# A change to a kernel

A Trainium2 kernel in raw Bass. Each change is traced through the code before it is run; then its result is given, and at the end why.

## The inputs

From the reference program:

~~~python
kernel_name = 'mk_adaln_ffn_d2_seqx_r8_5cb313'
~~~

The reference program's inputs, by name, type and shape:

~~~text
x: float32 [8, 128, 512]
itok_B_2_6: int32 [8]
condB_coeff: float32 [8]
mask_Bx4096x4096_ik1: int32 [8, 512, 512]
L0_cond_W_gate: float32 [1376, 512]
L0_cond_W_up: float32 [1376, 512]
L0_cond_W_down: float32 [512, 1376]
L0_cond_A_gate: float32 [1, 16, 16, 512]
L0_cond_B_gate: float32 [1, 16, 1376, 16]
L0_cond_A_up: float32 [1, 16, 16, 512]
L0_cond_B_up: float32 [1, 16, 1376, 16]
L0_cond_A_down: float32 [1, 16, 16, 1376]
L0_cond_B_down: float32 [1, 16, 512, 16]
L0_ffn_lora_A: float32 [8, 16, 512]
L0_ffn_lora_B: float32 [8, 512, 16]
L0_ffn_W: float32 [512, 512]
L0_ffn_bias: float32 [512]
L0_ffn_lora_weights: float32 [8]
L1_cond_W: float32 [512, 512]
L1_cond_b: float32 [512]
L1_ffn_A: float32 [64, 16, 512]
L1_ffn_B: float32 [64, 512, 16]
L1_ffn_Wr: float32 [64, 512]
~~~

## The kernel

This version passes the check below. Parts that the changes do not touch are left out, as marked.

~~~python
from contextlib import ExitStack
import numpy as np
import concourse.bass as bass
from concourse import mybir
F32 = mybir.dt.float32
F32R = mybir.dt.float32r
I32 = mybir.dt.int32
ALU = mybir.AluOpType
ACT = mybir.ActivationFunctionType
AX_X = mybir.AxisListType.X
P = 128
BATCH, SEQ, D = 8, 128, 512
T = BATCH * SEQ
KD = D // P
HALF = T // 2
PAIR = 2 * SEQ
NPAIR = BATCH // 2
F = 1376
FT = -(-F // P)
FPAD = FT * P
RANK = 16
ADAPTERS = 16
LORA_SCALE = 0.5
FFN_SCALE = 2.0
MOE_SCALE = 2.0
EXPERTS = 64
TOPK = 16
JT = EXPERTS * RANK // P
PREP = 5
DVE_SPLITS = 4
WC_RAW = 4
W0_AFTER = ((0, 1), (2,), (3,), ())
NEG = -3.0e38
WARM_UP = 10
AD_LOADS_AFTER = 3
AD_SPLITS_AFTER = (5, 6, 7, 8)
KB = 1024
AM_SLOTS = 4
H_ORDER = [(j + dj, s) for j in range(0, JT, AM_SLOTS) for s in range(2) for dj in range(AM_SLOTS)]
HALF_TAIL = len(H_ORDER) - AM_SLOTS
def build(nc, x_t, itok, itok_rows, row_base, coeff, mask_w, w_gu, w_dn, a_gu, a_dn, b_gu, b_dn,
          lora_a, lora_b, lora_w, w0_t, bias0, w1_t, bias1, wr_t, a_moe, b_moe, consts, out):
    with ExitStack() as ctx:
        base = -(-nc.sbuf_base // 32) * 32
        def sem(name):
            return ctx.enter_context(nc.semaphore(name))
        def at(name, shape, dtype, offset):
            return nc.alloc_sbuf_tensor_at(name, shape, dtype, offset=base + offset)
        R_CONST = 0
        R_X = R_CONST + 11 * KB // 4
        R_U = R_X + 32 * KB
        R_T = R_U + 40 * KB
        R_S = R_T + 8 * KB
        R_AD = R_S + 4 * KB
        R_ACT = R_AD + 32 * KB
        assert base + R_ACT + 88 * KB <= nc.sbuf_usable_end
        const_sb = at("const_sb", [P, 448], F32, R_CONST)
        block_mask = const_sb[:, 0:PAIR]
# ... lines 59 to 71 left out
        itok_first = at("itok_first", [P, NPAIR], I32, small + 544)
        row_sb = at("row_sb", [P, FT, NPAIR], I32, small + 576)
        row_of = at("row_of", [P, FT, NPAIR], I32, small + 768)
        def slots(name, shape, dtype, offset):
            return [at(f"{name}{u}", shape, dtype, R_U + 20 * KB * u + offset) for u in range(2)]
        x_hl = at("x_hl", [P, 2, KD, T], F32R, R_X)
        w_hl = slots("w_hl", [P, 2, 2, KD, P], F32R, 0)
        w_raw = slots("w_raw", [P, 2, KD, P], F32, 8 * KB)
        b_raw = slots("b_raw", [P, NPAIR, 2, P], F32, 12 * KB)
        b_st = slots("b_st", [P, NPAIR, 2, P], F32R, 16 * KB)
        t_st = at("t_st", [P, NPAIR, 2, PAIR], F32R, R_T)
        glu = at("glu", [P, 2, HALF], F32, R_S)
        act = at("act", [P, FT * 2 * T], F32R, R_ACT)
        st = R_ACT + 40 * KB
# ... lines 86 to 88 left out
        t_raw = at("t_raw", [P, NPAIR, PAIR], F32, st + 28 * KB)
# ... lines 90 to 127 left out
        hg = [at(f"hg{n}", [P, 2, 2, T], F32R, place) for n, place in enumerate(
            (R_X + 16 * KB, R_ACT, R_ACT + 16 * KB, R_ACT + 32 * KB))]
        bm_raw = at("bm_raw", [P, 2, JT, P], F32, R_U + 32 * KB)
        bm_hl = at("bm_hl", [P, 2, 2, JT, P], F32R, R_AD + 16 * KB)
        ps = ctx.enter_context(nc.psum_tensor("ps", [P, 8, 512], F32))
        dma_itok, dma_const, dma_small = sem("dma_itok"), sem("dma_const"), sem("dma_small")
        dma_w_first = [[sem(f"dma_w_first{u}_{k}") for k in range(KD)] for u in range(2)]
        dma_rows, row_step = sem("dma_rows"), sem("row_step")
        warm_set = sem("warm_set")
        dma_x0 = [sem(f"dma_x0_{k}") for k in range(KD)]
        dma_x1 = [sem(f"dma_x1_{k}") for k in range(KD)]
        dma_w = [sem(f"dma_w{u}") for u in range(2)]
        dma_b = [sem(f"dma_b{u}") for u in range(2)]
# ... lines 141 to 150 left out
        w_hi, w_lo, b_hi, b_lo = sem("w_hi"), sem("w_lo"), sem("b_hi"), sem("b_lo")
        a_hi, a_lo = sem("a_hi"), sem("a_lo")
        t_ready, t_masked, t_hi, t_lo = sem("t_ready"), sem("t_masked"), sem("t_hi"), sem("t_lo")
        gate_ready, up_ready = sem("gate_ready"), sem("up_ready")
        silu_done, glu_done, act_hi, act_lo = sem("silu_done"), sem("glu_done"), sem("act_hi"), sem("act_lo")
# ... lines 156 to 173 left out
        def ranks(b):
            return slice(RANK * (b % 2), RANK * (b % 2) + RANK)
        def a_part(stack, m, h, par):
            return stack[:].rearrange("q (k p) m h r -> q k p m h r", p=NPAIR)[:, :, :, m, h, ranks(par)]
        def a_own(m, par):
            return a_raw[:].rearrange("q (p two) k m r -> q k p two m r", two=2)[:, :, :, par, m]
        block = ctx.enter_context(nc.Block())
        @block.sync
        def _(sp):
            for k in range(KD):
                sp.dma_start(x_raw[:, k, 0:HALF], x_t[:, k, 0:HALF]).then_inc(dma_x0[k], 16)
            for k in range(KD):
                sp.dma_start(w_raw[1][:, :, k], w_gu[1, :, :, k]).then_inc(dma_w_first[1][k], 16)
            for k in range(KD):
                sp.dma_start(x_raw[:, k, HALF:T], x_t[:, k, HALF:T]).then_inc(dma_x1[k], 16)
            sp.wait_ge(dma_itok, 16)
            for b in range(BATCH):
                adapter = sp.value_load(itok_sb[0:1, b:b + 1], min_val=0, max_val=ADAPTERS - 1)
                sp.dma_start(a_raw[:, b].rearrange("q k m r -> q (k m r)"),
                             a_gu[bass.ds(adapter, 1)]).then_inc(dma_a, 16)
            sp.dma_start(const_sb[:], consts).then_inc(dma_const, 16)
            sp.dma_start(bias0_sb[:], bias0).then_inc(dma_small, 16)
            sp.dma_start(lora_w_sb[:], lora_w).then_inc(dma_small, 16)
            sp.dma_start(coeff_sb[:], coeff.partition_broadcast(P)).then_inc(dma_small, 16)
            def load_tile(f, slot):
                for made in (w_hi, w_lo):
                    sp.wait_ge(made, 2 * KD + f - 3)
                sp.dma_start(w_raw[slot][:], w_gu[bass.ds(f, 1)]).then_inc(dma_w[slot], 16)
            with sp.Fori(0, (FT - 3) // 2) as i:
                for u in range(2):
                    load_tile(2 * i + 2 + u, u)
            load_tile(FT - 1, 0)
            sp.wait_ge(up_ready, 2 * FT - 2)
            sp.dma_start(la_raw[:], lora_a).then_inc(dma_lora, 16)
            sp.dma_start(lb_raw[:], lora_b).then_inc(dma_lora, 16)
            sp.dma_start(w0_raw[:], w0_t).then_inc(dma_ffn_w, 16)
            sp.wait_ge(up_ready, 2 * FT)
            for f in range(2):
                sp.dma_start(wd_raw[:, f], w_dn[f]).then_inc(dma_wd[f], 16)
            def load_wd(f):
                sp.wait_ge(wd_hi, f - 1)
                sp.wait_ge(wd_lo, f - 1)
                sp.dma_start(wd_raw[:, f % 2], w_dn[f]).then_inc(dma_wd[f % 2], 16)
            def load_mask(b):
                if b >= WC_RAW:
                    sp.wait_ge(wc_lo, b - WC_RAW + 1)
                    sp.wait_ge(wc_hi, b - WC_RAW + 1)
                elif b == 3:
                    sp.wait_ge(w0_lo, KD)
                    sp.wait_ge(w0_hi, KD)
                sp.dma_start(wc_raw[b % WC_RAW][:].bitcast(I32), mask_w[b]).then_inc(dma_mask[b % WC_RAW], 16)
# ... lines 225 to 248 left out
            def load_am(j):
                if j >= 2:
                    sp.wait_ge(am_hi, j - 1)
                    sp.wait_ge(am_lo, j - 1)
                sp.dma_start(am_raw[:, j % 2], a_moe[j]).then_inc(dma_am[j % 2], 16)
# ... lines 254 to 270 left out
                half = slice(s * HALF, s * HALF + HALF)
                sp.dma_start(out[o, :, half], x2[:, o, half]).then_inc(dma_out, 16)
            sp.wait_ge(dma_out, 16 * 2 * KD)
        @block.gpsimd
        def _(pool):
            for k in range(2, KD):
                pool.dma_start(w_raw[0][:, :, k], w_gu[0, :, :, k]).then_inc(dma_w_first[0][k], 16)
            pool.dma_start(itok_sb[:], itok).then_inc(dma_itok, 16)
            pool.dma_start(itok_own[:], itok_rows).then_inc(dma_rows, 16)
            pool.dma_start(row_sb[:], row_base).then_inc(dma_rows, 16)
            pool.wait_ge(dma_rows, 32)
            nc.gpsimd.tensor_scalar(itok_first[:], itok_own[:], RANK, None, ALU.mult).then_inc(row_step, 1)
            pool.wait_ge(row_step, 1)
            nc.gpsimd.tensor_tensor(row_of[:], row_sb[:], itok_first[:].unsqueeze(1).broadcast_to([P, FT, NPAIR]),
                                    ALU.add).then_inc(row_step, 1)
            pool.wait_ge(row_step, 2)
            def load_b(f):
                for p in range(NPAIR):
                    nc.gpsimd.indirect_dma_start(
                        b_raw[f % 2][:, p].rearrange("q m f -> q (m f)"), None, b_gu,
                        bass.IndirectOffsetOnAxis(ap=row_of[:, f, p:p + 1], axis=0)).then_inc(dma_b[f % 2], 16)
            def load_ad():
                pool.wait_ge(dma_itok, 16)
                for b in range(BATCH):
                    adapter = pool.value_load(itok_sb[0:1, b:b + 1], min_val=0, max_val=ADAPTERS - 1)
                    pool.dma_start(ad_raw[:, b].rearrange("q f r -> q (f r)"),
                                   a_dn[bass.ds(adapter, 1)]).then_inc(dma_ad, 16)
            def split_ad(b):
                own = ad_st[:].rearrange("q (f p) c r -> q f p c r", p=NPAIR)[:, :, b // 2]
                nc.gpsimd.tensor_copy(own[:, :, 0:3, ranks(b)],
                                      ad_raw[:, b].unsqueeze(2).broadcast_to([P, FT, 3, RANK])).then_inc(ad_hi, 1)
                pool.wait_ge(ad_hi, b + 1)
                nc.gpsimd.tensor_tensor(own[:, :, 3, ranks(b)], ad_raw[:, b],
                                        own[:, :, 0, ranks(b)].bitcast(F32), ALU.subtract).then_inc(ad_lo, 1)
            pool.wait_ge(dma_x1[KD - 1], 16)
            load_b(0)
            load_b(1)
            for f in range(2, FT):
                pool.wait_ge(b_hi, f - 1)
                pool.wait_ge(b_lo, 2 * f - 2)
                load_b(f)
                if f == AD_LOADS_AFTER:
                    load_ad()
                if f == AD_SPLITS_AFTER[0]:
                    pool.wait_ge(dma_ad, 16 * BATCH)
                if f in AD_SPLITS_AFTER:
                    for b in range(2):
                        split_ad(2 * AD_SPLITS_AFTER.index(f) + b)
            pool.wait_ge(up_ready, 2 * FT)
            for p in range(NPAIR):
                nc.gpsimd.indirect_dma_start(
                    bd_raw[:, p], None, b_dn,
                    bass.IndirectOffsetOnAxis(ap=row_of[:, 0, p:p + 1], axis=0)).then_inc(dma_bd, 16)
            pool.wait_ge(dma_cond_w, 16)
            for b in range(BATCH):
                pool.wait_ge(wc_formed, b + 1)
                wc = wc_raw[b % WC_RAW]
                nc.gpsimd.tensor_tensor(wc[:], wc[:], w1_raw[:], ALU.add).then_inc(wc_added, 1)
            for b in range(DVE_SPLITS, BATCH):
                pool.wait_ge(wc_hi, b + 1)
                wc, wc_split = wc_raw[b % WC_RAW], wc_hl[b % PREP]
                nc.gpsimd.tensor_tensor(wc_split[:, 1], wc[:], wc_split[:, 0].bitcast(F32),
                                        ALU.subtract).then_inc(wc_lo_late, 1)
            def am_low(j):
                pool.wait_ge(am_hi, j + 1)
                nc.gpsimd.tensor_tensor(am_hl[:, j % AM_SLOTS, 1], am_raw[:, j % 2], am_hl[:, j % AM_SLOTS, 0].bitcast(F32),
                                        ALU.subtract).then_inc(am_lo, 1)
            def bm_low(o):
                pool.wait_ge(bm_hi, o + 1)
                nc.gpsimd.tensor_tensor(bm_hl[:, o % 2, 1], bm_raw[:, o % 2], bm_hl[:, o % 2, 0].bitcast(F32),
                                        ALU.subtract).then_inc(bm_lo, 1)
# ... lines 342 to 346 left out
        def _(act_e):
            def copy(out, in_):
                return nc.scalar.activation(out, in_, ACT.Copy)
            def x_high(k, s):
                if s == 0:
                    act_e.wait_ge(dma_x0[k], 16)
                else:
                    act_e.wait_ge(dma_x1[k], 16)
                half = slice(s * HALF, s * HALF + HALF)
                copy(x_hl[:, 0, k, half], x_raw[:, k, half]).then_inc(x_hi, 1)
            def split_w(f, slot, use):
                act_e.wait_ge(dma_w[slot], 16 * (use - 1))
                if not isinstance(f, int) or f >= 2:
                    act_e.wait_ge(up_ready, 2 * f - 2)
                copy(w_hl[slot][:, 0], w_raw[slot][:]).then_inc(w_hi, 1)
            def split_b(f, slot, use):
                act_e.wait_ge(dma_b[slot], 64 * use)
                copy(b_st[slot][:], b_raw[slot][:]).then_inc(b_hi, 1)
            def split(f, slot, use):
                split_w(f, slot, use)
                split_b(f, slot, use)
            def evacuate(f, bank, first=False):
                for s in range(2):
                    act_e.wait_ge(gate_ready, 2 * f + s + 1)
                    if not first:
                        act_e.wait_ge(act_lo, 2 * f + s - 1)
                    nc.scalar.activation(glu[:, s], ps[:, 4 * bank + 2 * s], ACT.Silu).then_inc(silu_done, 1)
                    act_e.wait_ge(glu_done, 2 * f + s + 1)
                    copy(act[:, bass.ds(f * (2 * T) + s * HALF, HALF)], glu[:, s]).then_inc(act_hi, 1)
            for k in range(2):
                act_e.dma_start(w_raw[0][:, :, k], w_gu[0, :, :, k]).then_inc(dma_w_first[0][k], 16)
            act_e.wait_ge(warm_set, 1)
            nc.scalar.activation(warm[:, P:P + 1], warm[:, 0:1], ACT.Silu)
            def w_first_high(u, k):
                act_e.wait_ge(dma_w_first[u][k], 16)
                copy(w_hl[u][:, 0, :, k], w_raw[u][:, :, k]).then_inc(w_hi, 1)
            for k in range(KD):
                x_high(k, 0)
                w_first_high(0, k)
            for k in range(KD):
                w_first_high(1, k)
            for k in range(KD):
                x_high(k, 1)
            act_e.wait_ge(dma_a, 16 * BATCH)
            for m in range(2):
                for par in range(2):
                    copy(a_part(a_st, m, 0, par), a_own(m, par)).then_inc(a_hi, 1)
            split_b(0, 0, 1)
            for g in range(2):
                two = slice(2 * g, 2 * g + 2)
                act_e.wait_ge(t_masked, 2 * g + 2)
                copy(t_st[0:64, two, 0], t_raw[0:64, two]).then_inc(t_hi, 1)
                copy(t_st[64:128, two, 1], t_raw[64:128, two]).then_inc(t_hi, 1)
                copy(t_st[64:96, two, 0], t_raw[0:32, two]).then_inc(t_hi, 1)
                copy(t_st[0:32, two, 1], t_raw[64:96, two]).then_inc(t_hi, 1)
            split_b(1, 1, 1)
            split(2, 0, 2)
            evacuate(0, 0, first=True)
            evacuate(1, 1)
            with act_e.Fori(0, (FT - 3) // 2) as i:
                for u in range(2):
                    split(2 * i + 3 + u, 1 - u, i + 2 + u)
                    evacuate(2 * i + 2 + u, u)
            act_e.wait_ge(up_ready, 2 * FT - 2)
            act_e.wait_ge(dma_lora, 32)
            copy(la_hl[:, 0], la_raw[:]).then_inc(lora_hi, 1)
            act_e.wait_ge(lb_scaled, 1)
            copy(lb_hl[:, 0], lb_raw[:]).then_inc(lora_hi, 1)
            evacuate(FT - 1, 0)
            def wd_high(f):
                act_e.wait_ge(dma_wd[f % 2], 16 * (f // 2 + 1))
                if f < 2:
                    act_e.wait_ge(up_ready, 2 * FT)
                else:
                    act_e.wait_ge(down_tiles, f - 1)
                copy(wd_hl[:, f % 2, 0], wd_raw[:, f % 2]).then_inc(wd_hi, 1)
            def form(b):
                act_e.wait_ge(dma_mask[b % WC_RAW], 16 * (b // WC_RAW + 1))
                act_e.wait_ge(coeff_done, 2)
                wc = wc_raw[b % WC_RAW]
                nc.scalar.activation(wc[:], wc[:].bitcast(I32), ACT.Identity, bias=coeff_neg[:, b:b + 1],
                                     scale=coeff2[:, b:b + 1]).then_inc(wc_formed, 1)
            def wc_high(b):
                act_e.wait_ge(wc_added, b + 1)
                if b < 3:
                    act_e.wait_ge(down_tiles, 2 * b + 2)
                elif b == 3:
                    act_e.wait_ge(d_ready, 2 * KD)
                elif b == 4:
                    act_e.wait_ge(x2_ready, 2 * KD)
                else:
                    act_e.wait_ge(c_ready, b - PREP + 1)
                copy(wc_hl[b % PREP][:, 0], wc_raw[b % WC_RAW][:]).then_inc(wc_hi, 1)
            def xs_high(b):
                act_e.wait_ge(x2_done, KD if b < BATCH // 2 else 2 * KD)
                if b >= 2:
                    act_e.wait_ge(c_ready, b - 1)
                copy(xs_hl[:, b % 2, 0], x2[:, :, b * SEQ:b * SEQ + SEQ]).then_inc(xs_hi, 1)
            def ct_high(b):
                act_e.wait_ge(ct_ready, b + 1)
                copy(c_hl[:, 0, :, b * SEQ:b * SEQ + SEQ],
                     ps[:, 2 + b % 2].rearrange("p (o t) -> p o t", t=SEQ)).then_inc(ct_hi, 1)
            def am_high(j):
                act_e.wait_ge(dma_am[j % 2], 16 * (j // 2 + 1))
                if j < AM_SLOTS:
                    act_e.wait_ge(c_ready, 5)
                else:
                    act_e.wait_ge(h_ready, H_ORDER.index((j - AM_SLOTS, 1)) + 1)
                copy(am_hl[:, j % AM_SLOTS, 0], am_raw[:, j % 2]).then_inc(am_hi, 1)
            def s_copy(s):
                act_e.wait_ge(s_ready, s + 1)
                copy(s_sb[:], ps[:, 4]).then_inc(s_copied, 1)
            def exponent(s):
                act_e.wait_ge(shifted, s + 1)
                nc.scalar.activation(expo[:], expo[:], ACT.Exp).then_inc(exp_done, 1)
            def gate_copy(s):
                act_e.wait_ge(gate_tr, s + 1)
                copy(gate_x[:, s], ps[:, 6]).then_inc(late_banks_free, 2)
            wd_high(0)
            wd_high(1)
# ... lines 467 to 508 left out
            def hg_high(n):
                j, s = H_ORDER[n]
                act_e.wait_ge(hg_mul, n + 1)
                copy(hg[j // 2][:, j % 2, 0, s * HALF:s * HALF + HALF], hg_raw[:, n % 2]).then_inc(hg_hi, 1)
            def bm_high(o):
                act_e.wait_ge(dma_bm[o % 2], 16 * (o // 2 + 1))
                if o >= 2:
                    act_e.wait_ge(o_ready, 2 * o - 2)
                copy(bm_hl[:, o % 2, 0], bm_raw[:, o % 2]).then_inc(bm_hi, 1)
            s_copy(1)
            gate_copy(0)
# ... lines 520 to 532 left out
        def _(dve):
            def low(out, whole, high):
                return nc.vector.tensor_tensor(out, whole, high.bitcast(F32), ALU.subtract)
            def x_low(k, s):
                n = KD * s + k
                dve.wait_ge(x_hi, n + 1)
                half = slice(s * HALF, s * HALF + HALF)
                low(x_hl[:, 1, k, half], x_raw[:, k, half], x_hl[:, 0, k, half]).then_inc(x_lo, 1)
            def w_low(f, slot):
                dve.wait_ge(w_hi, 2 * KD + f - 1)
                low(w_hl[slot][:, 1], w_raw[slot][:], w_hl[slot][:, 0]).then_inc(w_lo, 1)
            def b_low(f, slot):
                dve.wait_ge(b_hi, f + 1)
                for m, rows in enumerate((slice(64, 96), slice(0, 32))):
                    low(b_st[slot][rows, :, m], b_raw[slot][rows, :, m], b_st[slot][rows, :, m]).then_inc(b_lo, 1)
            def evacuate(f, bank):
                for s in range(2):
                    dve.wait_ge(silu_done, 2 * f + s + 1)
                    dve.wait_ge(up_ready, 2 * f + s + 1)
                    done = nc.vector.tensor_tensor(glu[:, s], glu[:, s], ps[:, 4 * bank + 2 * s + 1], ALU.mult)
                    done.then_inc(glu_done, 1)
                    dve.wait_ge(act_hi, 2 * f + s + 1)
                    low(act[:, bass.ds(f * (2 * T) + T + s * HALF, HALF)], glu[:, s],
                        act[:, bass.ds(f * (2 * T) + s * HALF, HALF)]).then_inc(act_lo, 1)
            nc.vector.memset(warm[:], 0.0).then_inc(warm_set, 1)
            def w_first_low(u, k):
                dve.wait_ge(w_hi, KD * u + k + 1)
                low(w_hl[u][:, 1, :, k], w_raw[u][:, :, k], w_hl[u][:, 0, :, k]).then_inc(w_lo, 1)
            for k in range(KD):
                x_low(k, 0)
                w_first_low(0, k)
            for k in range(KD):
                w_first_low(1, k)
            for k in range(KD):
                x_low(k, 1)
            for m in range(2):
                for par in range(2):
                    dve.wait_ge(a_hi, 2 * m + par + 1)
                    low(a_part(a_st, m, 1, par), a_own(m, par), a_part(a_st, m, 0, par)).then_inc(a_lo, 1)
            b_low(0, 0)
            dve.wait_ge(dma_const, 16)
            def t_mask(p):
                dve.wait_ge(t_ready, p + 1)
                nc.vector.tensor_tensor(t_raw[:, p], ps[:, 6 + p % 2, 0:PAIR], block_mask, ALU.mult).then_inc(t_masked, 1)
            def t_low(g):
                two = slice(2 * g, 2 * g + 2)
                dve.wait_ge(t_hi, 4 * g + 2)
                low(t_st[96:128, two, 0], t_raw[0:32, two], t_st[0:32, two, 0]).then_inc(t_lo, 1)
                low(t_st[32:64, two, 1], t_raw[64:96, two], t_st[64:96, two, 1]).then_inc(t_lo, 1)
            for p in range(NPAIR):
                t_mask(p)
            for g in range(2):
                t_low(g)
            b_low(1, 1)
            w_low(2, 0)
            b_low(2, 0)
            evacuate(0, 0)
            evacuate(1, 1)
            with dve.Fori(0, (FT - 3) // 2) as i:
                for u in range(2):
                    w_low(2 * i + 3 + u, 1 - u)
                    b_low(2 * i + 3 + u, 1 - u)
                    evacuate(2 * i + 2 + u, u)
            dve.wait_ge(dma_small, 48)
            dve.wait_ge(dma_lora, 32)
            nc.vector.tensor_scalar(lb_raw[:], lb_raw[:], lora_w_sb[:, 0:1], FFN_SCALE, ALU.mult,
                                    ALU.mult).then_inc(lb_scaled, 1)
            dve.wait_ge(lora_hi, 1)
            low(la_hl[:, 1], la_raw[:], la_hl[:, 0]).then_inc(lora_lo, 1)
            dve.wait_ge(lora_hi, 2)
            low(lb_hl[:, 1], lb_raw[:], lb_hl[:, 0]).then_inc(lora_lo, 1)
            nc.vector.tensor_scalar(coeff2[:], coeff_sb[:], 2.0, None, ALU.mult).then_inc(coeff_done, 1)
            nc.vector.tensor_scalar(coeff_neg[:], coeff_sb[:], -1.0, None, ALU.mult).then_inc(coeff_done, 1)
            evacuate(FT - 1, 0)
            def wd_low(f):
                dve.wait_ge(wd_hi, f + 1)
                low(wd_hl[:, f % 2, 1], wd_raw[:, f % 2], wd_hl[:, f % 2, 0]).then_inc(wd_lo, 1)
            wd_low(0)
            wd_low(1)
            dve.wait_ge(act_lo, 2 * FT)
            dve.wait_ge(dma_ffn_w, 16)
            for p in range(NPAIR):
                dve.wait_ge(td_ready, p + 1)
                nc.vector.tensor_tensor(td_raw[:, p], ps[:, 4 + p, 0:PAIR], block_mask, ALU.mult).then_inc(td_masked, 1)
                for k in W0_AFTER[p]:
                    dve.wait_ge(w0_ready, k + 1)
                    nc.vector.tensor_tensor(w0_raw[:, k], w0_raw[:, k], ps[:, k % 2], ALU.add).then_inc(w0_sum, 1)
            for p in range(NPAIR):
                dve.wait_ge(td_hi, p + 1)
                low(td_st[32:64, p], td_raw[32:64, p], td_st[32:64, p]).then_inc(td_lo, 1)
            for k in range(KD):
                dve.wait_ge(w0_hi, k + 1)
                low(w0_hl[:, 1, k], w0_raw[:, k], w0_hl[:, 0, k]).then_inc(w0_lo, 1)
            dve.wait_ge(bd_hi, 1)
            low(bd_st[64:96], bd_raw[64:96], bd_st[64:96]).then_inc(bd_lo, 1)
            def x2_add(s):
                dve.wait_ge(dma_x2[s], 16)
                for o in range(KD):
                    half = slice(s * HALF, s * HALF + HALF)
                    dve.wait_ge(x2_ready, KD * s + o + 1)
                    nc.vector.scalar_tensor_tensor(x2[:, o, half], ps[:, 4 * s + o], bias0_sb[:, o:o + 1],
                                                   x2[:, o, half], ALU.add, ALU.add).then_inc(x2_done, 1)
            def wc_low(b):
                dve.wait_ge(wc_hi, b + 1)
                low(wc_hl[b % PREP][:, 1], wc_raw[b % WC_RAW][:], wc_hl[b % PREP][:, 0]).then_inc(wc_lo, 1)
            def xs_low(b):
                dve.wait_ge(xs_hi, b + 1)
                low(xs_hl[:, b % 2, 1], x2[:, :, b * SEQ:b * SEQ + SEQ], xs_hl[:, b % 2, 0]).then_inc(xs_lo, 1)
            def c_bias(b):
                dve.wait_ge(c_ready, b + 1)
                if b >= 2:
                    dve.wait_ge(ct_ready, b - 1)
                nc.vector.tensor_tensor(c_tok[:, b % 2], ps[:, b % 2], bias1_sb[:], ALU.add).then_inc(c_done, 1)
            def ct_low(b):
                dve.wait_ge(ct_hi, b + 1)
                cols = slice(b * SEQ, b * SEQ + SEQ)
                low(c_hl[:, 1, :, cols], ps[:, 2 + b % 2].rearrange("p (o t) -> p o t", t=SEQ),
                    c_hl[:, 0, :, cols]).then_inc(ct_lo, 1)
            steps = [0]
            def step(ins):
                steps[0] += 1
                ins.then_inc(top_step, 1)
                dve.wait_ge(top_step, steps[0])
            def route_first8(s):
                dve.wait_ge(score_ready, s + 1)
                step(nc.vector.tensor_copy(score[:], ps[:, 5, 0:4 * EXPERTS].rearrange("p (t e) -> p t e", t=4)))
                for t in range(4):
                    last = nc.vector.max(top8[:, t, 0], score[:, t])
                step(last)
                nc.vector.tensor_tensor(expo[:], score[:], top8[:, :, 0, 0:1].broadcast_to([P, 4, EXPERTS]),
                                        ALU.subtract).then_inc(shifted, 1)
                for t in range(4):
                    last = nc.vector.match_replace(left1[:, t], top8[:, t, 0], score[:, t], NEG)
                step(last)
            def route_next8():
                for t in range(4):
                    last = nc.vector.max(top8[:, t, 1], left1[:, t])
                step(last)
                for t in range(4):
                    last = nc.vector.match_replace(left2[:, t], top8[:, t, 1], left1[:, t], NEG)
                step(last)
                step(nc.vector.tensor_tensor(left2[:], left2[:], score[:], ALU.not_equal))
            def route_gates(s):
                dve.wait_ge(exp_done, s + 1)
                step(nc.vector.tensor_tensor(left1[:], expo[:], left2[:], ALU.mult))
                step(nc.vector.tensor_reduce(gate_sum[:], left1[:], AX_X, ALU.add))
                step(nc.vector.reciprocal(gate_inv[:], gate_sum[:]))
                if s:
                    dve.wait_ge(gate_tr, s)
                for t in range(4):
                    last = nc.vector.tensor_scalar(
                        gate2[:, t], left1[:, t].unsqueeze(1).broadcast_to([P, 2, EXPERTS]),
                        gate_inv[:, t:t + 1], MOE_SCALE, ALU.mult, ALU.mult)
                last.then_inc(gate_done, 1)
# ... lines 687 to 714 left out
            def hg_gate(n):
                j, s = H_ORDER[n]
                dve.wait_ge(h_ready, n + 1)
                dve.wait_ge(late_banks_free, 2 * (s + 1))
                if n >= 2:
                    dve.wait_ge(hg_hi, n - 1)
                    dve.wait_ge(hg_lo, n - 1)
                nc.vector.tensor_tensor(hg_raw[:, n % 2], ps[:, n % 4], gate_x[:, s],
                                        ALU.mult).then_inc(hg_mul, 1)
            def hg_low(n):
                j, s = H_ORDER[n]
                half = slice(s * HALF, s * HALF + HALF)
                dve.wait_ge(hg_hi, n + 1)
                low(hg[j // 2][:, j % 2, 1, half], hg_raw[:, n % 2], hg[j // 2][:, j % 2, 0, half]).then_inc(hg_lo, 1)
            route_first8(1)
            hg_gate(0)
# ... lines 731 to 751 left out
        def _(pe):
            def mm3(out, w_high, w_low, m_high, m_low, start, stop):
                nc.tensor.matmul(out, w_high, m_high, start=start, stop=False)
                nc.tensor.matmul(out, w_high, m_low, start=False, stop=False)
                return nc.tensor.matmul(out, w_low, m_high, start=False, stop=stop)
            def halves(s):
                return slice(s * HALF, s * HALF + HALF)
            def project(slot, bank, m, s, first=False, part=range(KD)):
                for k in part:
                    if first:
                        pe.wait_ge(x_hi, KD * s + k + 1)
                        pe.wait_ge(x_lo, KD * s + k + 1)
                    mm3(ps[:, 4 * bank + 2 * s + m], w_hl[slot][:, 0, m, k], w_hl[slot][:, 1, m, k],
                        x_hl[:, 0, k, halves(s)], x_hl[:, 1, k, halves(s)], k == 0, False)
            def adapt(slot, bank, m, s):
                for h in range(2):
                    last = nc.tensor.matmul(ps[:, 4 * bank + 2 * s + m, h * PAIR:h * PAIR + PAIR],
                                            b_st[slot][:, 2 * s + h, m], t_st[:, 2 * s + h, m],
                                            start=False, stop=h == 1)
                last.then_inc(up_ready if m else gate_ready, 1)
            pe.wait_ge(warm_set, 1)
            for _ in range(WARM_UP):
                nc.tensor.matmul(ps[:, 7, 0:P], warm[:, 0:P], warm[:, 0:P], start=True, stop=True)
            def project_first(u, k):
                pe.wait_ge(w_hi, KD * u + k + 1)
                pe.wait_ge(x_hi, k + 1)
                for m in range(2):
                    nc.tensor.matmul(ps[:, 4 * u + m], w_hl[u][:, 0, m, k], x_hl[:, 0, k, halves(0)],
                                     start=k == 0, stop=False)
                pe.wait_ge(x_lo, k + 1)
                for m in range(2):
                    nc.tensor.matmul(ps[:, 4 * u + m], w_hl[u][:, 0, m, k], x_hl[:, 1, k, halves(0)],
                                     start=False, stop=False)
                pe.wait_ge(w_lo, KD * u + k + 1)
                for m in range(2):
                    nc.tensor.matmul(ps[:, 4 * u + m], w_hl[u][:, 1, m, k], x_hl[:, 0, k, halves(0)],
                                     start=False, stop=False)
            for u in range(2):
                for k in range(KD):
                    project_first(u, k)
            for k in range(KD):
                for m in range(2):
                    project(0, 0, m, 1, first=True, part=range(k, k + 1))
            pe.wait_ge(a_hi, 4)
            pe.wait_ge(a_lo, 4)
            for p in range(NPAIR):
                cols = slice(p * PAIR, p * PAIR + PAIR)
                if p >= 2:
                    pe.wait_ge(t_masked, p - 1)
                for k in range(KD):
                    stack = a_st[:, NPAIR * k + p].rearrange("p m h r -> p (m h r)")
                    for h in range(2):
                        last = nc.tensor.matmul(ps[:, 6 + p % 2, 0:PAIR], stack, x_hl[:, h, k, cols],
                                                start=(k == 0 and h == 0), stop=(k == KD - 1 and h == 1))
                last.then_inc(t_ready, 1)
            for m in range(2):
                pe.wait_ge(t_masked, 3 + m)
                project(1, 1, m, 1)
            pe.wait_ge(b_hi, 1)
            pe.wait_ge(b_lo, 2)
            for s in range(2):
                pe.wait_ge(t_hi, 4 * s + 4)
                pe.wait_ge(t_lo, 2 * s + 2)
# ... lines 815 to 821 left out
            def tile_half(f, u, s):
                pe.wait_ge(silu_done, 2 * f + s - 3)
                project(u, u, 0, s)
                if s == 0:
                    pe.wait_ge(b_hi, f + 1)
                    pe.wait_ge(b_lo, 2 * f + 2)
                adapt(u, u, 0, s)
                pe.wait_ge(glu_done, 2 * f + s - 3)
                project(u, u, 1, s)
                adapt(u, u, 1, s)
            with pe.Fori(0, (FT - 3) // 2) as i:
                for u in range(2):
                    f = 2 * i + 2 + u
                    pe.wait_ge(w_hi, 2 * KD + f - 1)
                    pe.wait_ge(w_lo, 2 * KD + f - 1)
                    tile_half(f, u, 0)
                    tile_half(f, u, 1)
            pe.wait_ge(w_hi, 2 * KD + FT - 2)
            pe.wait_ge(w_lo, 2 * KD + FT - 2)
            for s in range(2):
                tile_half(FT - 1, 0, s)
            def act_part(f, h, lo, n):
                at0 = f * 2 * T + h * T + lo
                return act[:, at0:at0 + n]
            pe.wait_ge(ad_hi, BATCH)
            pe.wait_ge(ad_lo, BATCH)
            pe.wait_ge(glu_done, 2 * FT - 2)
            for p in range(NPAIR):
                for f in range(FT):
                    pe.wait_ge(act_hi, 2 * f + p // 2 + 1)
                    pe.wait_ge(act_lo, 2 * f + p // 2 + 1)
                    stack = ad_st[:, NPAIR * f + p].rearrange("p c r -> p (c r)")
                    for h in range(2):
# ... lines 855 to 858 left out
                if p == 0:
                    pe.wait_ge(lora_hi, 2)
                    pe.wait_ge(lora_lo, 2)
                    pe.wait_ge(glu_done, 2 * FT - 1)
                for k in W0_AFTER[p]:
                    if k >= 2:
                        pe.wait_ge(w0_sum, k - 1)
                    cols = slice(k * P, k * P + P)
                    mm3(ps[:, k % 2], la_hl[:, 0, cols], la_hl[:, 1, cols], lb_hl[:, 0], lb_hl[:, 1], True,
                        True).then_inc(w0_ready, 1)
            pe.wait_ge(glu_done, 2 * FT)
            for f in range(FT):
                pe.wait_ge(wd_hi, f + 1)
# ... lines 872 to 920 left out
            def turn(b):
                pe.wait_ge(c_done, b + 1)
                if b >= 2:
                    pe.wait_ge(ct_lo, b - 1)
                for o in range(KD):
                    last = nc.tensor.transpose(ps[:, 2 + b % 2, o * SEQ:o * SEQ + SEQ],
                                               c_tok[:, b % 2, o * P:o * P + P], ident)
                last.then_inc(ct_ready, 1)
            def scores(s):
                pe.wait_ge(ct_hi, 4 * s + 4)
                pe.wait_ge(ct_lo, 4 * s + 4)
                pe.wait_ge(x2_done, 2 * KD)
                pe.wait_ge(wr_hi, 1)
                pe.wait_ge(wr_lo, 1)
                for k in range(KD):
                    for h in range(2):
                        last = nc.tensor.matmul(ps[:, 4], wr_st[:, k].rearrange("p h e -> p (h e)"),
                                                c_hl[:, h, k, halves(s)], start=(k == 0 and h == 0),
                                                stop=(k == KD - 1 and h == 1))
                last.then_inc(s_ready, 1)
            def turn_scores(s):
                pe.wait_ge(s_copied, s + 1)
                for t in range(4):
                    last = nc.tensor.matmul(ps[:, 5, t * EXPERTS:(t + 1) * EXPERTS], s_sb[:, t * P:t * P + P],
                                            ident2, start=True, stop=True)
                last.then_inc(score_ready, 1)
            def turn_gates(s):
                pe.wait_ge(gate_done, s + 1)
                if s:
                    pe.wait_ge(late_banks_free, 2)
                for t in range(4):
                    last = nc.tensor.transpose(ps[:, 6, t * P:t * P + P],
                                               gate2[:, t].rearrange("p c e -> p (c e)"), ident)
                last.then_inc(gate_tr, 1)
            def experts(n, part=range(KD)):
                j, s = H_ORDER[n]
                pe.wait_ge(am_hi, j + 1)
                pe.wait_ge(am_lo, j + 1)
                if n >= 4:
                    pe.wait_ge(hg_mul, n - 3)
                for k in part:
                    last = mm3(ps[:, n % 4], am_hl[:, j % AM_SLOTS, 0, k], am_hl[:, j % AM_SLOTS, 1, k],
                               c_hl[:, 0, k, halves(s)], c_hl[:, 1, k, halves(s)], k == 0, k == KD - 1)
                    if k == KD - 1:
                        last.then_inc(h_ready, 1)
# ... lines 966 to 1001 left out
def constants():
    row, col = np.arange(P)[:, None], np.arange(PAIR)[None, :]
    own = (row % 32) // RANK == col // SEQ
    eye = np.eye(P)
    return np.concatenate([LORA_SCALE * own, eye, eye[:, :EXPERTS] + eye[:, EXPERTS:]], 1).astype(np.float32)
def rows_of_tiles():
    row = np.arange(P)[:, None, None] % RANK
    tile = ADAPTERS * RANK * np.arange(FT)[None, :, None]
    return np.broadcast_to(row + tile, (P, FT, NPAIR)).astype(np.int32)
def features_first(w, tiles):
    return w.T.reshape(tiles, P, -1).transpose(1, 0, 2)
def kernel(x, itok_B_2_6, condB_coeff, mask_Bx4096x4096_ik1, L0_cond_W_gate, L0_cond_W_up, L0_cond_W_down,
# ... lines 1014 to 1018 left out
    def pad_f(w, axis):
        widths = [(0, 0)] * w.ndim
        widths[axis] = (0, FPAD - F)
        return np.pad(w, widths)
    a = {k: np.asarray(v) for k, v in locals().items() if isinstance(v, np.ndarray) or hasattr(v, "dtype")}
    w_gu = np.stack([pad_f(a["L0_cond_W_gate"], 0), pad_f(a["L0_cond_W_up"], 0)])
    w_gu = w_gu.reshape(2, FT, P, KD, P).transpose(1, 4, 0, 3, 2)
    w_dn = pad_f(a["L0_cond_W_down"], 1).T.reshape(FT, P, D)
    b_t = {m: a[f"L0_cond_B_{m}"][0].transpose(0, 2, 1) for m in ("gate", "up", "down")}
    a_gu = np.stack([a["L0_cond_A_gate"][0], a["L0_cond_A_up"][0]])
    b_gu = np.stack([pad_f(b_t["gate"], 2), pad_f(b_t["up"], 2)])
    ins = {
        "x_t": features_first(a["x"].reshape(T, D), KD),
        "itok": a["itok_B_2_6"].reshape(1, BATCH),
        "itok_rows": np.tile(np.repeat(a["itok_B_2_6"].reshape(NPAIR, 2).T, RANK, axis=0), (4, 1)),
# ... lines 1034 to 1057 left out
    args = [nc.dram_tensor(k, v.shape, mybir.dt.from_np(v.dtype), kind="ExternalInput").ap() for k, v in ins.items()]
    out = nc.dram_tensor("out", (KD, P, T), F32, kind="ExternalOutput").ap()
# ... lines 1060 to 1063 left out
~~~

## The check

Each version is built for the chip and then run in the instruction-level simulator with its race detector on. The run must end, and the outputs must be finite and agree with the reference within bounds. A version can fail by a data race, a semaphore race, a deadlock, NaN or inf, wrong values, a read of memory that it has not written, or a refusal by the build. The simulator fills memory that was never written with NaN and refuses most reads of bytes that still belong to an earlier tile.

## Change 1, to the kernel above

~~~diff
--- before.py
+++ after.py
@@ -75,8 +75,8 @@
         def slots(name, shape, dtype, offset):
             return [at(f"{name}{u}", shape, dtype, R_U + 20 * KB * u + offset) for u in range(2)]
         x_hl = at("x_hl", [P, 2, KD, T], F32R, R_X)
-        w_hl = slots("w_hl", [P, 2, 2, KD, P], F32R, 0)
-        w_raw = slots("w_raw", [P, 2, KD, P], F32, 8 * KB)
+        w_hl = slots("w_hl", [P, 2, KD, 2, P], F32R, 0)
+        w_raw = slots("w_raw", [P, KD, 2, P], F32, 8 * KB)
         b_raw = slots("b_raw", [P, NPAIR, 2, P], F32, 12 * KB)
         b_st = slots("b_st", [P, NPAIR, 2, P], F32R, 16 * KB)
         t_st = at("t_st", [P, NPAIR, 2, PAIR], F32R, R_T)
@@ -131,7 +131,9 @@
         bm_hl = at("bm_hl", [P, 2, 2, JT, P], F32R, R_AD + 16 * KB)
         ps = ctx.enter_context(nc.psum_tensor("ps", [P, 8, 512], F32))
         dma_itok, dma_const, dma_small = sem("dma_itok"), sem("dma_const"), sem("dma_small")
-        dma_w_first = [[sem(f"dma_w_first{u}_{k}") for k in range(KD)] for u in range(2)]
+        dma_w_chunk = [sem(f"dma_w_chunk{k}") for k in range(KD)]
+        dma_w_second = sem("dma_w_second")
+        w0_used = sem("w0_used")
         dma_rows, row_step = sem("dma_rows"), sem("row_step")
         warm_set = sem("warm_set")
         dma_x0 = [sem(f"dma_x0_{k}") for k in range(KD)]
@@ -182,8 +184,8 @@
         def _(sp):
             for k in range(KD):
                 sp.dma_start(x_raw[:, k, 0:HALF], x_t[:, k, 0:HALF]).then_inc(dma_x0[k], 16)
-            for k in range(KD):
-                sp.dma_start(w_raw[1][:, :, k], w_gu[1, :, :, k]).then_inc(dma_w_first[1][k], 16)
+            sp.dma_start(w_raw[1][:], w_gu[1]).then_inc(dma_w_second, 16)
+            sp.dma_start(const_sb[:], consts).then_inc(dma_const, 16)
             for k in range(KD):
                 sp.dma_start(x_raw[:, k, HALF:T], x_t[:, k, HALF:T]).then_inc(dma_x1[k], 16)
             sp.wait_ge(dma_itok, 16)
@@ -191,7 +193,6 @@
                 adapter = sp.value_load(itok_sb[0:1, b:b + 1], min_val=0, max_val=ADAPTERS - 1)
                 sp.dma_start(a_raw[:, b].rearrange("q k m r -> q (k m r)"),
                              a_gu[bass.ds(adapter, 1)]).then_inc(dma_a, 16)
-            sp.dma_start(const_sb[:], consts).then_inc(dma_const, 16)
             sp.dma_start(bias0_sb[:], bias0).then_inc(dma_small, 16)
             sp.dma_start(lora_w_sb[:], lora_w).then_inc(dma_small, 16)
             sp.dma_start(coeff_sb[:], coeff.partition_broadcast(P)).then_inc(dma_small, 16)
@@ -274,7 +275,7 @@
         @block.gpsimd
         def _(pool):
             for k in range(2, KD):
-                pool.dma_start(w_raw[0][:, :, k], w_gu[0, :, :, k]).then_inc(dma_w_first[0][k], 16)
+                pool.dma_start(w_raw[0][:, k], w_gu[0, :, k]).then_inc(dma_w_chunk[k], 16)
             pool.dma_start(itok_sb[:], itok).then_inc(dma_itok, 16)
             pool.dma_start(itok_own[:], itok_rows).then_inc(dma_rows, 16)
             pool.dma_start(row_sb[:], row_base).then_inc(dma_rows, 16)
@@ -356,7 +357,9 @@
                 copy(x_hl[:, 0, k, half], x_raw[:, k, half]).then_inc(x_hi, 1)
             def split_w(f, slot, use):
                 act_e.wait_ge(dma_w[slot], 16 * (use - 1))
-                if not isinstance(f, int) or f >= 2:
+                if isinstance(f, int) and f == 2:
+                    act_e.wait_ge(w0_used, 1)
+                else:
                     act_e.wait_ge(up_ready, 2 * f - 2)
                 copy(w_hl[slot][:, 0], w_raw[slot][:]).then_inc(w_hi, 1)
             def split_b(f, slot, use):
@@ -365,21 +368,27 @@
             def split(f, slot, use):
                 split_w(f, slot, use)
                 split_b(f, slot, use)
-            def evacuate(f, bank, first=False):
+            def silu(f, s, bank):
+                act_e.wait_ge(gate_ready, 2 * f + s + 1)
+                nc.scalar.activation(glu[:, s], ps[:, 4 * bank + 2 * s], ACT.Silu).then_inc(silu_done, 1)
+            def act_high(f, s):
+                act_e.wait_ge(glu_done, 2 * f + s + 1)
+                copy(act[:, bass.ds(f * (2 * T) + s * HALF, HALF)], glu[:, s]).then_inc(act_hi, 1)
+            def evacuate(f, bank):
                 for s in range(2):
-                    act_e.wait_ge(gate_ready, 2 * f + s + 1)
-                    if not first:
-                        act_e.wait_ge(act_lo, 2 * f + s - 1)
-                    nc.scalar.activation(glu[:, s], ps[:, 4 * bank + 2 * s], ACT.Silu).then_inc(silu_done, 1)
-                    act_e.wait_ge(glu_done, 2 * f + s + 1)
-                    copy(act[:, bass.ds(f * (2 * T) + s * HALF, HALF)], glu[:, s]).then_inc(act_hi, 1)
+                    act_e.wait_ge(act_lo, 2 * f + s - 1)
+                    silu(f, s, bank)
+                    act_high(f, s)
             for k in range(2):
-                act_e.dma_start(w_raw[0][:, :, k], w_gu[0, :, :, k]).then_inc(dma_w_first[0][k], 16)
+                act_e.dma_start(w_raw[0][:, k], w_gu[0, :, k]).then_inc(dma_w_chunk[k], 16)
             act_e.wait_ge(warm_set, 1)
             nc.scalar.activation(warm[:, P:P + 1], warm[:, 0:1], ACT.Silu)
             def w_first_high(u, k):
-                act_e.wait_ge(dma_w_first[u][k], 16)
-                copy(w_hl[u][:, 0, :, k], w_raw[u][:, :, k]).then_inc(w_hi, 1)
+                if u == 0:
+                    act_e.wait_ge(dma_w_chunk[k], 16)
+                else:
+                    act_e.wait_ge(dma_w_second, 16)
+                copy(w_hl[u][:, 0, k], w_raw[u][:, k]).then_inc(w_hi, 1)
             for k in range(KD):
                 x_high(k, 0)
                 w_first_high(0, k)
@@ -392,16 +401,21 @@
                 for par in range(2):
                     copy(a_part(a_st, m, 0, par), a_own(m, par)).then_inc(a_hi, 1)
             split_b(0, 0, 1)
+            split_b(1, 1, 1)
+            split_w(2, 0, 2)
             for g in range(2):
                 two = slice(2 * g, 2 * g + 2)
-                act_e.wait_ge(t_masked, 2 * g + 2)
+                act_e.wait_ge(t_masked, g + 1)
                 copy(t_st[0:64, two, 0], t_raw[0:64, two]).then_inc(t_hi, 1)
                 copy(t_st[64:128, two, 1], t_raw[64:128, two]).then_inc(t_hi, 1)
                 copy(t_st[64:96, two, 0], t_raw[0:32, two]).then_inc(t_hi, 1)
                 copy(t_st[0:32, two, 1], t_raw[64:96, two]).then_inc(t_hi, 1)
-            split_b(1, 1, 1)
-            split(2, 0, 2)
-            evacuate(0, 0, first=True)
+            for s in range(2):
+                silu(0, s, 0)
+            act_e.wait_ge(up_ready, 2)
+            split_b(2, 0, 2)
+            for s in range(2):
+                act_high(0, s)
             evacuate(1, 1)
             with act_e.Fori(0, (FT - 3) // 2) as i:
                 for u in range(2):
@@ -545,19 +559,23 @@
                 dve.wait_ge(b_hi, f + 1)
                 for m, rows in enumerate((slice(64, 96), slice(0, 32))):
                     low(b_st[slot][rows, :, m], b_raw[slot][rows, :, m], b_st[slot][rows, :, m]).then_inc(b_lo, 1)
+            def gate(f, s, bank):
+                dve.wait_ge(silu_done, 2 * f + s + 1)
+                dve.wait_ge(up_ready, 2 * f + s + 1)
+                nc.vector.tensor_tensor(glu[:, s], glu[:, s], ps[:, 4 * bank + 2 * s + 1],
+                                        ALU.mult).then_inc(glu_done, 1)
+            def act_low(f, s):
+                dve.wait_ge(act_hi, 2 * f + s + 1)
+                low(act[:, bass.ds(f * (2 * T) + T + s * HALF, HALF)], glu[:, s],
+                    act[:, bass.ds(f * (2 * T) + s * HALF, HALF)]).then_inc(act_lo, 1)
             def evacuate(f, bank):
                 for s in range(2):
-                    dve.wait_ge(silu_done, 2 * f + s + 1)
-                    dve.wait_ge(up_ready, 2 * f + s + 1)
-                    done = nc.vector.tensor_tensor(glu[:, s], glu[:, s], ps[:, 4 * bank + 2 * s + 1], ALU.mult)
-                    done.then_inc(glu_done, 1)
-                    dve.wait_ge(act_hi, 2 * f + s + 1)
-                    low(act[:, bass.ds(f * (2 * T) + T + s * HALF, HALF)], glu[:, s],
-                        act[:, bass.ds(f * (2 * T) + s * HALF, HALF)]).then_inc(act_lo, 1)
+                    gate(f, s, bank)
+                    act_low(f, s)
             nc.vector.memset(warm[:], 0.0).then_inc(warm_set, 1)
             def w_first_low(u, k):
                 dve.wait_ge(w_hi, KD * u + k + 1)
-                low(w_hl[u][:, 1, :, k], w_raw[u][:, :, k], w_hl[u][:, 0, :, k]).then_inc(w_lo, 1)
+                low(w_hl[u][:, 1, k], w_raw[u][:, k], w_hl[u][:, 0, k]).then_inc(w_lo, 1)
             for k in range(KD):
                 x_low(k, 0)
                 w_first_low(0, k)
@@ -571,22 +589,26 @@
                     low(a_part(a_st, m, 1, par), a_own(m, par), a_part(a_st, m, 0, par)).then_inc(a_lo, 1)
             b_low(0, 0)
             dve.wait_ge(dma_const, 16)
-            def t_mask(p):
-                dve.wait_ge(t_ready, p + 1)
-                nc.vector.tensor_tensor(t_raw[:, p], ps[:, 6 + p % 2, 0:PAIR], block_mask, ALU.mult).then_inc(t_masked, 1)
+            def t_mask(g):
+                dve.wait_ge(t_ready, 2 * g + 2)
+                nc.vector.tensor_tensor(t_raw[:, 2 * g:2 * g + 2], ps[:, 6 + g].rearrange("q (p n) -> q p n", p=2),
+                                        block_mask.unsqueeze(1).broadcast_to([P, 2, PAIR]), ALU.mult).then_inc(t_masked, 1)
             def t_low(g):
                 two = slice(2 * g, 2 * g + 2)
                 dve.wait_ge(t_hi, 4 * g + 2)
                 low(t_st[96:128, two, 0], t_raw[0:32, two], t_st[0:32, two, 0]).then_inc(t_lo, 1)
                 low(t_st[32:64, two, 1], t_raw[64:96, two], t_st[64:96, two, 1]).then_inc(t_lo, 1)
-            for p in range(NPAIR):
-                t_mask(p)
+            for g in range(2):
+                t_mask(g)
+            w_low(2, 0)
             for g in range(2):
                 t_low(g)
             b_low(1, 1)
-            w_low(2, 0)
+            for s in range(2):
+                gate(0, s, 0)
             b_low(2, 0)
-            evacuate(0, 0)
+            for s in range(2):
+                act_low(0, s)
             evacuate(1, 1)
             with dve.Fori(0, (FT - 3) // 2) as i:
                 for u in range(2):
@@ -761,8 +783,9 @@
                     if first:
                         pe.wait_ge(x_hi, KD * s + k + 1)
                         pe.wait_ge(x_lo, KD * s + k + 1)
-                    mm3(ps[:, 4 * bank + 2 * s + m], w_hl[slot][:, 0, m, k], w_hl[slot][:, 1, m, k],
-                        x_hl[:, 0, k, halves(s)], x_hl[:, 1, k, halves(s)], k == 0, False)
+                    last = mm3(ps[:, 4 * bank + 2 * s + m], w_hl[slot][:, 0, k, m], w_hl[slot][:, 1, k, m],
+                               x_hl[:, 0, k, halves(s)], x_hl[:, 1, k, halves(s)], k == 0, False)
+                return last
             def adapt(slot, bank, m, s):
                 for h in range(2):
                     last = nc.tensor.matmul(ps[:, 4 * bank + 2 * s + m, h * PAIR:h * PAIR + PAIR],
@@ -776,36 +799,35 @@
                 pe.wait_ge(w_hi, KD * u + k + 1)
                 pe.wait_ge(x_hi, k + 1)
                 for m in range(2):
-                    nc.tensor.matmul(ps[:, 4 * u + m], w_hl[u][:, 0, m, k], x_hl[:, 0, k, halves(0)],
+                    nc.tensor.matmul(ps[:, 4 * u + m], w_hl[u][:, 0, k, m], x_hl[:, 0, k, halves(0)],
                                      start=k == 0, stop=False)
                 pe.wait_ge(x_lo, k + 1)
                 for m in range(2):
-                    nc.tensor.matmul(ps[:, 4 * u + m], w_hl[u][:, 0, m, k], x_hl[:, 1, k, halves(0)],
+                    nc.tensor.matmul(ps[:, 4 * u + m], w_hl[u][:, 0, k, m], x_hl[:, 1, k, halves(0)],
                                      start=False, stop=False)
                 pe.wait_ge(w_lo, KD * u + k + 1)
                 for m in range(2):
-                    nc.tensor.matmul(ps[:, 4 * u + m], w_hl[u][:, 1, m, k], x_hl[:, 0, k, halves(0)],
+                    nc.tensor.matmul(ps[:, 4 * u + m], w_hl[u][:, 1, k, m], x_hl[:, 0, k, halves(0)],
                                      start=False, stop=False)
             for u in range(2):
                 for k in range(KD):
                     project_first(u, k)
             for k in range(KD):
                 for m in range(2):
-                    project(0, 0, m, 1, first=True, part=range(k, k + 1))
+                    last = project(0, 0, m, 1, first=True, part=range(k, k + 1))
+            last.then_inc(w0_used, 1)
             pe.wait_ge(a_hi, 4)
             pe.wait_ge(a_lo, 4)
             for p in range(NPAIR):
                 cols = slice(p * PAIR, p * PAIR + PAIR)
-                if p >= 2:
-                    pe.wait_ge(t_masked, p - 1)
                 for k in range(KD):
                     stack = a_st[:, NPAIR * k + p].rearrange("p m h r -> p (m h r)")
                     for h in range(2):
-                        last = nc.tensor.matmul(ps[:, 6 + p % 2, 0:PAIR], stack, x_hl[:, h, k, cols],
+                        last = nc.tensor.matmul(ps[:, 6 + p // 2, PAIR * (p % 2):PAIR * (p % 2) + PAIR], stack, x_hl[:, h, k, cols],
                                                 start=(k == 0 and h == 0), stop=(k == KD - 1 and h == 1))
                 last.then_inc(t_ready, 1)
             for m in range(2):
-                pe.wait_ge(t_masked, 3 + m)
+                pe.wait_ge(t_masked, m + 1)
                 project(1, 1, m, 1)
             pe.wait_ge(b_hi, 1)
             pe.wait_ge(b_lo, 2)
@@ -1022,7 +1044,7 @@
         return np.pad(w, widths)
     a = {k: np.asarray(v) for k, v in locals().items() if isinstance(v, np.ndarray) or hasattr(v, "dtype")}
     w_gu = np.stack([pad_f(a["L0_cond_W_gate"], 0), pad_f(a["L0_cond_W_up"], 0)])
-    w_gu = w_gu.reshape(2, FT, P, KD, P).transpose(1, 4, 0, 3, 2)
+    w_gu = w_gu.reshape(2, FT, P, KD, P).transpose(1, 4, 3, 0, 2)
     w_dn = pad_f(a["L0_cond_W_down"], 1).T.reshape(FT, P, D)
     b_t = {m: a[f"L0_cond_B_{m}"][0].transpose(0, 2, 1) for m in ("gate", "up", "down")}
     a_gu = np.stack([a["L0_cond_A_gate"][0], a["L0_cond_A_up"][0]])
~~~

### Trace

1. The diff in order.
 - `w_hl` becomes `[P, 2, KD, 2, P]` and `w_raw` `[P, KD, 2, P]`, with the same bytes and offsets.
 - `dma_w_first` (8 semaphores) gives way to `dma_w_chunk` (4), `dma_w_second` and `w0_used`.
 - SP loads `w_raw[1]` in one DMA, and `const_sb` moves earlier.
 - Pool and ACT load `w_raw[0][:, k]` per chunk.
 - ACT: `split_w(2)` waits `w0_used`; `evacuate` is cut into `silu` and `act_high`; `split_b(1)` and `split_w(2)` move before the `t_st` copies; both tile 0 silus come first.
 - DVE: `gate` and `act_low` are split out; `t_mask` works on two pairs; `w_low(2, 0)` moves up.
 - PE: index order changes, `w0_used` is added, the t products pack two pairs per bank in banks 6 and 7, and the waits on `t_masked` change.
 - Host: `w_gu` is transposed `(1, 4, 3, 0, 2)`.

2. Layout. The reshape `(2, FT, P, KD, P)` has axes (m, f, out, k, in). The new transpose gives (f, in, k, m, out). `w_gu[1]` is `[P, KD, 2, P]`, equal to `w_raw[1][:]`. `w_gu[0, :, k]` is `[P, 2, P]`, equal to `w_raw[0][:, k]`. Matmuls read `w_hl[slot][:, 0, k, m]`, which is in × out for matrix m. Do any printed old-order readers remain? `project`, `project_first`, `w_first_high` and `w_first_low` are all converted, and the whole-tile splits do not index k or m. The layout is consistent.

3. First weight loads. Chunks 0 and 1 come from ACT and 2 and 3 from Pool, each to 16 on its own `dma_w_chunk[k]`. `w_first_high(0, k)` waits for that one, and `w_first_high(1, k)` waits `dma_w_second` at 16, which is the full DMA count. The Trainium skill's DMA page says that only the full 16 means the data has landed. `const_sb` is 448·4 = 1792 bytes inside its own 2816, its DMA needs no wait, and DVE still waits `dma_const` 16 before the mask.

4. Overwriting `w_hl[0]` early. `split_w(2, 0, 2)` waits `dma_w[0]` ≥ 16 and `w0_used` ≥ 1, in place of `up_ready` 2. Is PE finished with slot 0 by then? The readers are `project_first(0, k)` and `project(0, 0, m, 1, ...)`. The increment sits on the last matmul of k = 3, m = 1, the final such call. The skill's TensorE page says matmuls start and complete in program order, so it covers all of them. Printed later code uses slot 1 next, and slot 0 again only in tile 2. PE lines 815 to 821 are left out; the printed context places them at the adapter products, and nothing is guessed about them. DVE's `w_low(2, 0)` waits `w_hi` ≥ 2·4+2−1 = 9, which is exactly `split_w(2)`, so the low half inherits the order.

5. Could `split_w(2)` block for ever? SP's `load_tile(2, 0)` waits `w_hi` and `w_lo` ≥ 7, and ACT and DVE reach 8 before this. SP's only earlier wait is `dma_itok`. `w0_used` needs `x_hi` and `x_lo` 8, also produced earlier. Nothing there depends on the later t copies. `load_tile(4, 0)` waits 9 on both, so `w_raw[0]` is consumed first; `load_tile(3, 1)` waits 8. The symbolic `split` in the loop takes the `else` branch: f = 3 needs `up_ready` 4, and the last, f = 10, needs 18.

6. Packed t products. p = 0 writes bank 6 columns 0:256, p = 1 columns 256:512; p = 2 and 3 do so in bank 7. Does the `start` of p = 1 spoil p = 0? It clears the bits over the bank but not data, by the skill's PSUM page, and the group of p = 0 has ended because its k and h loops close inside p. Groups run one after another, so no partial sum is lost.

7. The removed wait `t_masked, p - 1` guarded bank reuse by p = 2 and 3. Now bank 7 has no earlier reader and bank 6 is not reused by t. `t_mask(g)` waits `t_ready` 2g+2: 2 for bank 6, 4 for bank 7. PE may write bank 7 while DVE reads bank 6, which are different banks. Then `project(1, 1, m, 1)` writes bank 4+2+m: m = 0 waits `t_masked` 1, m = 1 waits 2. Those are exactly the readers of banks 6 and 7.

8. `t_mask` operands: `ps[:, 6+g]` viewed as `[P, 2, 256]`, the mask `unsqueeze(1).broadcast_to([P, 2, PAIR])`, and output `t_raw[:, 2g:2g+2]` of the same shape. One input is PSUM and one SBUF, legal for VectorE. ACT's copies wait `t_masked` g+1, matching both pairs. `t_low(g)` waits `t_hi` 4g+2, and those copies waited `t_masked`, so DVE's own write of `t_raw` is complete before it is read.

9. New ACT and DVE order. ACT: `split_b(0)`, `split_b(1)`, `split_w(2)`, t copies, `silu(0, 0)`, `silu(0, 1)`, `up_ready` 2, `split_b(2)`, `act_high` twice. DVE: `b_low(0)`, masks, `w_low(2)`, `t_low` twice, `b_low(1)`, `gate` twice, `b_low(2)`, `act_low` twice. Is there a cycle? Pool sends `load_b(1)` without a wait on splits, so `split_b(1)` proceeds. PE's t products need `a_hi` and `a_lo` 4, produced earlier. `t_hi` reaches 8 and `t_lo` 4 before any gate wait, so tile 0 adaption can finish. `split_b(2)` needs `load_b(2)`, behind `b_hi` 1 and `b_lo` 2. `b_low(2)` needs `b_hi` 3, which ACT gives without waiting on `glu_done`. `act_high` then finds `glu_done` 1 and 2. No cycle appears.

10. `b_st[0]` reuse: ACT waits `up_ready` 2, meaning both halves of tile 0's up adaption. `up_ready` counts once per half, and the original `evacuate(0, ...)` used the same numbering. `b_low(2)` follows through `b_hi` 3. `b_lo` still reaches 2, 4, 6 in tile order, so Pool's f = 3 wait (`b_hi` 2, `b_lo` 4) means tile 1.

11. `glu` reuse: tile 0 uses two separate columns, `glu[:, 0]` and `glu[:, 1]`. `evacuate(1, 1)` waits `act_lo` 1, then 2, before overwriting each; `act_lo` implies `act_hi` for that half. PE's `tile_half(2, 0, s)` waits `silu_done` s+1 before banks 0 and 2, and `glu_done` s+1 before banks 1 and 3, matching the reordered readers. In the loop f = 6 and at f = 10, `evacuate` calls the same operations and waits as before.

12. `act` is 88 KB over `R_ACT`; `t_raw` lies at 68 KB in it, in tile 8's part, long after `t_low`. Tile 0 writes 0 to 8 KB no earlier in dependency terms than before, after the t copies. `b_st[1]` has its own slot bytes. Semaphores fall from 8 to 6.

13. Weighing up: the riskiest new access is the early write of `w_hl[0]`, closed by `last.then_inc(w0_used, 1)` with `act_e.wait_ge(w0_used, 1)`. Bank packing is closed by `pe.wait_ge(t_masked, m + 1)`. No fault was found in the printed lines, so a pass is expected, with the left-out adapter lines as the residue.

Verdict before the run: it passes the check (chance of passing: 90 in 100).

### Result

The version passed the check. It also gave the right result on a Trainium2 chip.

## Why change 1 passed

A near version failed with a data race:

~~~text
PsumBankConflict: PSUM bank conflict (core 0): DVE READ(ps) and the earlier PE WRITE(ps) both use PSUM bank 6, partitions 0-31, and nothing orders them: the earlier instruction is PE instruction #98 and engine DVE is only synchronized with PE instructions through #90.
Prior Instruction I-1921 :  PE Matmult out=[dt.float32@ps_set+3328:[[4096, 128], [1, 256]]] in=[dt.float32r@x_hl_63_set+7424:[[8192, 128], [1, 256]], dt.float32r@a_st_77_set+1664:[[2048, 128], [1, 128]]] start_tensor_calc=False stop_tensor_calc=True tile_size=(128, 128) tile_position=(0, 0)  update:S[t_ready]++1
[cut]
~~~

From that version to this one (the hunks that bear on the fault; 3 others are left out):

~~~diff
--- before.py
+++ after.py
@@ -579,7 +590,8 @@
             b_low(0, 0)
             dve.wait_ge(dma_const, 16)
-            def t_mask(p):
-                dve.wait_ge(t_ready, p + 1)
-                nc.vector.tensor_tensor(t_raw[:, p], ps[:, 6 + p // 2, PAIR * (p % 2):PAIR * (p % 2) + PAIR], block_mask, ALU.mult).then_inc(t_masked, 1)
+            def t_mask(g):
+                dve.wait_ge(t_ready, 2 * g + 2)
+                nc.vector.tensor_tensor(t_raw[:, 2 * g:2 * g + 2], ps[:, 6 + g].rearrange("q (p n) -> q p n", p=2),
+                                        block_mask.unsqueeze(1).broadcast_to([P, 2, PAIR]), ALU.mult).then_inc(t_masked, 1)
             def t_low(g):
                 two = slice(2 * g, 2 * g + 2)
@@ -587,12 +599,15 @@
                 low(t_st[96:128, two, 0], t_raw[0:32, two], t_st[0:32, two, 0]).then_inc(t_lo, 1)
                 low(t_st[32:64, two, 1], t_raw[64:96, two], t_st[64:96, two, 1]).then_inc(t_lo, 1)
-            for p in range(NPAIR):
-                t_mask(p)
+            for g in range(2):
+                t_mask(g)
             w_low(2, 0)
             for g in range(2):
                 t_low(g)
             b_low(1, 1)
+            for s in range(2):
+                gate(0, s, 0)
             b_low(2, 0)
-            evacuate(0, 0)
+            for s in range(2):
+                act_low(0, s)
             evacuate(1, 1)
             with dve.Fori(0, (FT - 3) // 2) as i:
@@ -813,5 +828,5 @@
                 last.then_inc(t_ready, 1)
             for m in range(2):
-                pe.wait_ge(t_masked, 2 * m + 2)
+                pe.wait_ge(t_masked, m + 1)
                 project(1, 1, m, 1)
             pe.wait_ge(b_hi, 1)
~~~

The place most easily broken is the packing of two t products into one PSUM bank. PE writes p = 0 to columns 0:256 of bank 6 and p = 1 to columns 256:512. DVE may read the bank only when both are finished, and `dve.wait_ge(t_ready, 2 * g + 2)` does that: 2 for bank 6, 4 for bank 7.

The near version kept `dve.wait_ge(t_ready, p + 1)` with the packed address `ps[:, 6 + p // 2, ...]`. Its mask for p = 0 could start at `t_ready` 1 while PE filled the other half.

The message fits. Offset 3328 is 6·512 + 256, so PE #98 is the last product of p = 1. Each p has 4·2 = 8 matmuls, so #90 ends p = 0. The DVE read is likely the p = 0 mask; the message does not print that instruction.

The columns are disjoint, but the rule goes by bank and quadrant. The message applies it to bank 6, partitions 0-31, and the Trainium skill's PSUM page says that such an overlap at disjoint columns raises a collision error on trn2. The near version on a chip: not run.

Before the change, `ps[:, 6 + p % 2, 0:PAIR]` put neighbouring p in different banks, and `pe.wait_ge(t_masked, p - 1)` guarded the reuse.

The trace in hindsight. Step 7 decided it: `t_mask(g)` waits `t_ready` 2 for bank 6 and 4 for bank 7.

Step 13 is false where it says "Bank packing is closed by `pe.wait_ge(t_masked, m + 1)`". That line only keeps `project(1, 1, m, 1)` off banks 6 and 7 until they are masked. The line that closes the packing is `dve.wait_ge(t_ready, 2 * g + 2)`. Step 13 also names the early write of `w_hl[0]` as the riskiest; the near run broke on the bank instead.

Steps 4 and 9 rested partly on the left-out PE lines around the adapter products. The pass settles, for the simulator, that those lines leave no conflict or deadlock with the new order; the correct chip run supports this for that run.

To carry over. When two matmul groups are packed into one PSUM bank and quadrant, and no wait holds the later group back until the read is done, check that a reader on another engine waits for the last group in that bank, not only for the columns it reads.
